# A change to a kernel

A Trainium2 kernel in raw Bass. Each change is traced through the code before it is run; then its result is given, and at the end why.

## The inputs

From the reference program:

~~~python
kernel_name = 'mk_adj_resnorm_d1_adj_r2_06c082'
_drawn_inputs = setup_inputs
def setup_inputs(seed: int=0):
    np.random.seed(seed)
    _w = jnp.asarray
    def _rec_inputs():
        import jax
        import jax.numpy as jnp
        _gk = jax.random.key(seed)
        x = -0.0002928 + 1 * jax.random.normal(jax.random.fold_in(_gk, 1), (8, 2048, 128), jnp.float32)
        _a = jax.random.bernoulli(jax.random.fold_in(_gk, 2), 0.0078125, (8, 2048, 2048))
        _a = jnp.logical_or(_a, jnp.eye(2048, dtype=bool))
        _af = _a.astype(jnp.float32)
        _af = _af * jax.random.uniform(jax.random.fold_in(_gk, 3), (8, 2048, 2048), jnp.float32, 0.05, 1)
        adj = _af
        return (x, adj)
    x, adj = _rec_inputs()
    def _L0_gnn_setup():
        import jax, jax.numpy as jnp
        import numpy as np
        ALPHA = 0.2
        MLP_ALPHA = 0.01
        EPS = 1e-05
        def leaky(x, a):
            return jnp.where(x >= 0, x, a * x)
        key = jax.random.key(seed)
        ks = jax.random.split(key, 12)
        B, N, FIN, FOUT, K = (4, 2048, 128, 128, 64)
        s = 0.05
        return {'h': jax.random.normal(ks[0], (B, N, FIN), jnp.float32), 'adj': jax.random.uniform(ks[1], (B, N, N), jnp.float32), 'W': jax.random.normal(ks[2], (FIN, FOUT), jnp.float32) * s, 'a': jax.random.normal(ks[3], (FOUT, 1), jnp.float32) * s, 'ln_g': jnp.ones((FOUT,), jnp.float32), 'ln_b': jnp.zeros((FOUT,), jnp.float32), 'W1': jax.random.normal(ks[4], (FOUT, FOUT), jnp.float32) * s, 'b1': jnp.zeros((FOUT,), jnp.float32), 'W2': jax.random.normal(ks[5], (FOUT, FOUT), jnp.float32) * s, 'b2': jnp.zeros((FOUT,), jnp.float32), 'W3': jax.random.normal(ks[6], (FOUT, FOUT), jnp.float32) * s, 'b3': jnp.zeros((FOUT,), jnp.float32), 'k': K}
    _L0_gnn_all = _L0_gnn_setup()
    _L0_gnn_in = {k: v for k, v in _L0_gnn_all.items() if k in ('W', 'a', 'ln_g', 'ln_b', 'W1', 'b1', 'W2', 'b2', 'W3', 'b3')}
    del _L0_gnn_all
    return {'x': x, 'adj': adj, 'L0_gnn_W': _L0_gnn_in['W'], 'L0_gnn_a': _L0_gnn_in['a'], 'L0_gnn_ln_g': _L0_gnn_in['ln_g'], 'L0_gnn_ln_b': _L0_gnn_in['ln_b'], 'L0_gnn_W1': _L0_gnn_in['W1'], 'L0_gnn_b1': _L0_gnn_in['b1'], 'L0_gnn_W2': _L0_gnn_in['W2'], 'L0_gnn_b2': _L0_gnn_in['b2'], 'L0_gnn_W3': _L0_gnn_in['W3'], 'L0_gnn_b3': _L0_gnn_in['b3']}
def setup_inputs(seed=0):
    import zlib
    import numpy as np
    out = dict(_drawn_inputs(seed))
    spreads = {'L0_gnn_ln_g': (1.0, 0.2),
     'L0_gnn_ln_b': (0.0, 0.1),
     'L0_gnn_b1': (0.0, 0.1),
     'L0_gnn_b2': (0.0, 0.1),
     'L0_gnn_b3': (0.0, 0.1)}
    factors = {'adj': 6.205, 'L0_gnn_a': 5.857}
    for name, (base, spread) in spreads.items():
        noise = np.random.default_rng([zlib.crc32(name.encode()), seed]).standard_normal(out[name].shape)
        drawn = base * np.exp(spread * noise) if base else spread * noise
        out[name] = jnp.asarray(drawn.astype(out[name].dtype))
    for name, factor in factors.items():
        out[name] = (out[name] * factor).astype(out[name].dtype)
    return out
~~~

## The kernel

This version passes the check below.

~~~python
import concourse.bass as bass
from concourse import mybir
from contextlib import ExitStack
B, N, F, BLK = 8, 2048, 128, 64
P = 128
TG = 4
ROWS = TG * P
GROUPS = B * N // ROWS
GPB = N // ROWS
BG = ROWS // BLK
EPS = 1e-5
SLOPE_E, SLOPE = 0.2, 0.01
FIRST, LAST = -2, GROUPS + 3
LOOP_FROM, LOOP_TO = 6, 30
class Group:
    def __init__(self, i, k):
        self.i, self.k = i, k
    def __add__(self, d):
        return Group(self.i, self.k + d)
    def __sub__(self, d):
        return Group(self.i, self.k - d)
    def real(self):
        return not isinstance(self.i, int) or 0 <= 4 * self.i + self.k < GROUPS
    def ring(self, size):
        return self.k % size
    def batch(self):
        return self.i + self.k // GPB
    def done(self, per=1):
        return self.i * (4 * per) + (self.k + 1) * per
    def dma_done(self, dmas=1):
        return (self.i + self.k // 4 + 1) * (16 * dmas)
def wait(eng, sem, group, per=1):
    if isinstance(group.i, int) and group.done(per) <= 0:
        return
    eng.wait_ge(sem, group.done(per))
def slots(eng, slot, late=0):
    for n in range(FIRST, LOOP_FROM - late):
        slot(Group(0, n))
    with eng.Fori(LOOP_FROM // 4, LOOP_TO // 4) as i:
        for k in range(4):
            slot(Group(i, LOOP_FROM % 4 + k - late))
    for n in range(LOOP_TO - late, LAST + 1):
        slot(Group(0, n))
def program(nc, x, adj, W, a, ln_g, ln_b, W1, b1, W2, b2, W3, b3, out):
    f32, bf16 = mybir.dt.float32, mybir.dt.bfloat16
    ALU, ACT, AX = mybir.AluOpType, mybir.ActivationFunctionType, mybir.AxisListType
    ctx = ExitStack()
    with ctx:
        def sb(name, shape, dt=f32):
            return ctx.enter_context(nc.sbuf_tensor(name, shape, dt))
        def ps(name, shape, dt=f32):
            return ctx.enter_context(nc.psum_tensor(name, shape, dt))
        def sem(name):
            return ctx.enter_context(nc.semaphore(name))
        W_sb, W1_sb, W2_sb, W3_sb = (sb(f"{n}_sb", [P, F]) for n in ("W", "W1", "W2", "W3"))
        a_sb, b1_sb, b2_sb = (sb(f"{n}_sb", [P, 1]) for n in ("a", "b1", "b2"))
        g_bc, b_bc, b3_bc = (sb(f"{n}_bc", [P, F]) for n in ("g", "b", "b3"))
        WT = sb("WT", [P, F])
        WW1 = sb("WW1", [P, F])
        wa_bc = sb("wa_bc", [P, F])
        a_wide = sb("a_wide", [P, P])
        Wc, W3c, b3c = sb("Wc", [P, F]), sb("W3c", [P, F]), sb("b3c", [P, F])
        wmean = sb("wmean", [P, 3])
        ident = sb("ident", [P, P])
        ones_f = sb("ones_f", [P, P])
        ones = sb("ones", [P, P], bf16)
        b3_hi, b3_mid, b3_lo = (sb(f"b3_{n}", [P, F], bf16) for n in ("hi", "mid", "lo"))
        b3_rest, b3_rest2 = sb("b3_rest", [P, F]), sb("b3_rest2", [P, F])
        b3_rows = sb("b3_rows", [P, TG, F], bf16)
        b3_sel = sb("b3_sel", [P, F])
        b3_sel2 = sb("b3_sel2", [P, F])
        eps = sb("eps", [P, 1])
        xt = [sb(f"x{i}", [P, TG, F]) for i in range(4)]
        at = [sb(f"adj{i}", [P, TG, BLK]) for i in range(4)]
        xw = [sb(f"xw{i}", [P, TG, F]) for i in range(2)]
        e_x = [sb(f"e_x{i}", [P, TG]) for i in range(2)]
        e_lk = [sb(f"e_lk{i}", [P, TG]) for i in range(2)]
        score = [sb(f"score{i}", [P, TG, BLK]) for i in range(2)]
        smax = [sb(f"smax{i}", [P, TG]) for i in range(2)]
        prob = [sb(f"prob{i}", [P, TG, BLK]) for i in range(2)]
        psum_ = [sb(f"probsum{i}", [P, TG]) for i in range(2)]
        pinv = [sb(f"probinv{i}", [P, TG]) for i in range(2)]
        pT = [sb(f"pT{i}", [P, TG, 2, BLK]) for i in range(2)]
        sx = [sb(f"sx{i}", [P, ROWS]) for i in range(2)]
        y1 = [sb(f"y1_{i}", [P, ROWS]) for i in range(2)]
        y2 = [sb(f"y2_{i}", [P, ROWS]) for i in range(2)]
        up1 = [sb(f"up1_{i}", [P, ROWS]) for i in range(2)]
        up2 = [sb(f"up2_{i}", [P, ROWS]) for i in range(2)]
        b1_up, b2_up = sb("b1_up", [P, 1]), sb("b2_up", [P, 1])
        b1_s, b2_s, b2_all, b2_wide = sb("b1_s", [P, 1]), sb("b2_s", [P, 1]), sb("b2_all", [P, 1]), sb("b2_wide", [P, P])
        junk = sb("junk", [P, 2, TG, F])
        ssq = [sb(f"ssq{i}", [P, TG]) for i in range(2)]
        u = [sb(f"u{i}", [P, TG, F]) for i in range(4)]
        t1 = [sb(f"t{i}", [P, TG, F]) for i in range(2)]
        r = [sb(f"r{i}", [P, TG, F]) for i in range(2)]
        stats = sb("stats", [P, 2, TG, 6])
        mv = [sb(f"mv{i}", [P, TG, 2]) for i in range(2)]
        o = [sb(f"o{i}", [P, TG, F]) for i in range(4)]
        small = lambda n: [[sb(f"{n}{j}{i}", [P, TG]) for i in range(2)] for j in range(2)]
        var, lnv, y0, y0sq, corr, rstd = (small(n) for n in ("var", "lnv", "y0_", "y0sq", "corr", "rstd"))
        nmr = [sb(f"nmr{i}", [P, TG]) for i in range(2)]
        pt_ps = [ps(f"pt_ps{i}", [P, 512]) for i in range(2)]
        sx_ps, y1_ps, y2_ps = ps("sx_ps", [P, 512]), ps("y1_ps", [P, 512]), ps("y2_ps", [P, 512])
        z_ps = [ps(f"z_ps{i}", [P, TG, F]) for i in range(2)]
        w_loaded = sem("w_loaded")
        const_made = sem("const_made")
        setup_pe = sem("setup_pe")
        setup_dve = sem("setup_dve")
        x_loaded = [sem(f"x_loaded{i}") for i in range(4)]
        adj_loaded = [sem(f"adj_loaded{i}") for i in range(4)]
        stored = [sem(f"stored{i}") for i in range(4)]
        xw_made = sem("xw_made")
        e_summed = sem("e_summed")
        e_made = sem("e_made")
        scaled = sem("scaled")
        max_made = sem("max_made")
        shifted = sem("shifted")
        exp_made = sem("exp_made")
        sum_made = sem("sum_made")
        inv_made = sem("inv_made")
        prob_made = sem("prob_made")
        transposed = sem("transposed")
        pT_made = sem("pT_made")
        sx_done = sem("sx_done")
        sx_made = sem("sx_made")
        l1_done = sem("l1_done")
        up1_made = sem("up1_made")
        up2_made = sem("up2_made")
        y1_made = sem("y1_made")
        l2_done = sem("l2_done")
        y2_made = sem("y2_made")
        z_done = sem("z_done")
        ssq_made = sem("ssq_made")
        u_made = sem("u_made")
        t_made = sem("t_made")
        r_made = sem("r_made")
        stats_made = sem("stats_made")
        mv_made = sem("mv_made")
        var_made, ln_made, y0_made, sq_made, corr_made, rstd_made = (
            [sem(f"{n}{j}") for j in range(2)]
            for n in ("var_made", "ln_made", "y0_made", "sq_made", "corr_made", "rstd_made"))
        nmr_made = sem("nmr_made")
        o_made = sem("o_made")
        x_flat = x.rearrange("b n f -> (b n) f")
        out_flat = out.rearrange("b n f -> (b n) f")
        def rows_of(flat, g):
            return bass.AP(tensor=flat.tensor, offset=g.i * (4 * ROWS * F) + g.k * (ROWS * F),
                           ap=[[F, P], [P * F, TG], [1, F]])
        def blocks_of(g, t):
            step = BLK * (N + 1)
            return bass.AP(tensor=adj.tensor, offset=g.batch() * (N * N) + ((g.k % GPB) * BG + t) * step,
                           ap=[[N, BLK], [2 * step, TG], [1, BLK]])
        def wide(v):
            return v[:, :].rearrange("p (s o) -> p s o", o=1).broadcast_to([P, TG, BLK])
        def each_tile(v):
            return v[:, :].rearrange("p (o f) -> p o f", o=1).broadcast_to([P, TG, F])
        block = ctx.enter_context(nc.Block())
        @block.sync
        def _(sync):
            def load(g):
                if not g.real():
                    return
                wait(sync, sx_done, g - 4)
                wait(sync, u_made, g - 4)
                sync.dma_start(xt[g.ring(4)][:, :, :], rows_of(x_flat, g)).then_inc(x_loaded[g.ring(4)], 16)
                wait(sync, scaled, g - 4)
                for t in range(2):
                    sync.dma_start(at[g.ring(4)][BLK * t:BLK * t + BLK, :, :],
                                   blocks_of(g, t)).then_inc(adj_loaded[g.ring(4)], 16)
            def slot(n):
                load(n + 4)
                g = n - 4
                if g.real():
                    wait(sync, o_made, g)
                    sync.dma_start(rows_of(out_flat, g), o[g.ring(4)][:, :, :]).then_inc(stored[g.ring(4)], 16)
            load(Group(0, 0))
            weights = [(W_sb, W), (a_sb, a), (W1_sb, W1), (W3_sb, W3), (W2_sb, W2)]
            for dst, src in weights:
                sync.dma_start(dst[:, :], src[:, :]).then_inc(w_loaded, 16)
            for dst, src in ((b1_sb, b1), (b2_sb, b2)):
                sync.dma_start(dst[:, :], src.rearrange("(p o) -> p o", o=1)).then_inc(w_loaded, 16)
            for dst, src in ((g_bc, ln_g), (b_bc, ln_b), (b3_bc, b3)):
                sync.dma_start(dst[:, :], src.rearrange("(o f) -> o f", o=1).broadcast_to([P, F])).then_inc(w_loaded, 16)
            load(Group(0, 1))
            slots(sync, slot, late=2)
            for k in range(4):
                sync.wait_ge(stored[k], 16 * (GROUPS // 4))
        @block.gpsimd
        def _(pool):
            pool.memset(ident[:, :], 0.0).then_inc(const_made, 1)
            pool.memset(ones_f[:, :], 1.0).then_inc(const_made, 1)
            pool.wait_ge(const_made, 1)
            pool.affine_select(out=ident[:, :], in_=ident[:, :], compare_op=ALU.not_equal, fill=1.0,
                               base=0, pattern=[[-1, P]], channel_multiplier=1).then_inc(const_made, 1)
            pool.memset(ones[:, :], 1.0).then_inc(const_made, 1)
            pool.memset(eps[:, :], EPS).then_inc(const_made, 1)
            pool.memset(b3_rows[:, :, :], 0.0).then_inc(const_made, 1)
            for i in range(2):
                pool.memset(pT[i][:, :, :, :], 0.0).then_inc(const_made, 1)
            pool.wait_ge(setup_dve, 3)
            def slot(n):
                g = n - 4
                if g.real():
                    wait(pool, r_made, g)
                    if not isinstance(g.i, int) or g.k >= 4:
                        pool.wait_ge(stored[g.ring(4)], (g - 4).dma_done())
                g = n + 1
                if g.real():
                    wait(pool, inv_made, g)
                    wait(pool, exp_made, g)
                    pool.tensor_tensor(prob[g.ring(2)][:, :, :], prob[g.ring(2)][:, :, :],
                                       wide(pinv[g.ring(2)]), ALU.mult).then_inc(prob_made, 1)
                g = n + 2
                if g.real():
                    pool.wait_ge(x_loaded[g.ring(4)], g.dma_done())
                    wait(pool, e_summed, g - 2)
                    pool.tensor_tensor(xw[g.ring(2)][:, :, :], xt[g.ring(4)][:, :, :], each_tile(wa_bc),
                                       ALU.mult).then_inc(xw_made, 1)
                g = n - 4
                if g.real():
                    pool.wait_ge(const_made, 8)
                    wait(pool, rstd_made[1], g)
                    wait(pool, nmr_made, g)
                    for s in range(TG):
                        last = pool.tensor_scalar(o[g.ring(4)][:, s, :], r[g.ring(2)][:, s, :],
                                                  rstd[1][g.ring(2)][:, s:s + 1], nmr[g.ring(2)][:, s:s + 1],
                                                  op0=ALU.mult, op1=ALU.add)
                    last.then_inc(o_made, 1)
                g = n + 2
                if g.real():
                    pool.wait_ge(adj_loaded[g.ring(4)], g.dma_done(2))
                    wait(pool, e_made, g)
                    wait(pool, exp_made, g - 2)
                    pool.tensor_tensor(score[g.ring(2)][:, :, :], at[g.ring(4)][:, :, :],
                                       wide(e_lk[g.ring(2)]), ALU.mult).then_inc(scaled, 1)
                    wait(pool, max_made, g)
                    wait(pool, scaled, g)
                    pool.tensor_tensor(score[g.ring(2)][:, :, :], score[g.ring(2)][:, :, :],
                                       wide(smax[g.ring(2)]), ALU.subtract).then_inc(shifted, 1)
            slots(pool, slot)
        @block.vector
        def _(dve):
            dve.wait_ge(w_loaded, 16 * 10)
            dve.wait_ge(const_made, 8)
            V = nc.vector
            V.tensor_scalar(a_wide[:, :], ones_f[:, :], a_sb[:, 0:1], None, op0=ALU.mult).then_inc(setup_dve, 1)
            dve.wait_ge(setup_pe, 1)
            V.tensor_copy(WT[:, :], sx_ps[:, 0:P]).then_inc(setup_dve, 1)
            dve.wait_ge(setup_pe, 2)
            V.tensor_copy(wa_bc[:, :], y1_ps[:, 0:F]).then_inc(setup_dve, 1)
            dve.wait_ge(setup_pe, 3)
            V.tensor_copy(WW1[:, :], y2_ps[:, 0:F]).then_inc(setup_dve, 1)
            done = 4
            for j, (src, dst) in enumerate(((W_sb, Wc), (W3_sb, W3c), (b3_bc, b3c))):
                V.tensor_reduce(wmean[:, j:j + 1], src[:, :], op=ALU.add, axis=AX.X).then_inc(setup_dve, 1)
                dve.wait_ge(setup_dve, done + 1)
                V.tensor_scalar(wmean[:, j:j + 1], wmean[:, j:j + 1], 1.0 / F, None, op0=ALU.mult).then_inc(setup_dve, 1)
                dve.wait_ge(setup_dve, done + 2)
                V.tensor_scalar(dst[:, :], src[:, :], wmean[:, j:j + 1], None, op0=ALU.subtract).then_inc(setup_dve, 1)
                done += 3
            def then(instruction):
                nonlocal done
                instruction.then_inc(setup_dve, 1)
                done += 1
                dve.wait_ge(setup_dve, done)
            then(V.tensor_scalar(b1_up[:, :], b1_sb[:, :], 1 - SLOPE, None, op0=ALU.mult))
            then(V.tensor_scalar(b1_s[:, :], b1_sb[:, :], SLOPE, None, op0=ALU.mult))
            dve.wait_ge(setup_pe, 4)
            then(V.tensor_tensor(b2_all[:, :], b2_sb[:, :], y1_ps[:, F:F + 1], ALU.add))
            then(V.tensor_scalar(b2_up[:, :], b2_all[:, :], 1 - SLOPE, None, op0=ALU.mult))
            then(V.tensor_scalar(b2_s[:, :], b2_all[:, :], SLOPE, None, op0=ALU.mult))
            then(V.tensor_scalar(b2_wide[:, :], ones_f[:, :], b2_s[:, 0:1], None, op0=ALU.mult))
            dve.wait_ge(setup_pe, 5)
            then(V.tensor_tensor(b3c[:, :], b3c[:, :], y2_ps[:, F:2 * F], ALU.add))
            then(V.tensor_copy(b3_hi[:, :], b3c[:, :]))
            then(V.tensor_tensor(b3_rest[:, :], b3c[:, :], b3_hi[:, :], ALU.subtract))
            then(V.tensor_copy(b3_mid[:, :], b3_rest[:, :]))
            then(V.tensor_tensor(b3_rest2[:, :], b3_rest[:, :], b3_mid[:, :], ALU.subtract))
            then(V.tensor_copy(b3_lo[:, :], b3_rest2[:, :]))
            then(V.tensor_scalar(b3_sel[:, :], b3_hi[:, :], ident[:, 0:1], None, op0=ALU.mult))
            then(V.scalar_tensor_tensor(b3_sel2[:, :], b3_mid[:, :], ident[:, 1:2], b3_sel[:, :], op0=ALU.mult, op1=ALU.add))
            then(V.scalar_tensor_tensor(b3_sel[:, :], b3_lo[:, :], ident[:, 2:3], b3_sel2[:, :], op0=ALU.mult, op1=ALU.add))
            V.tensor_copy(b3_rows[:, :, :], each_tile(b3_sel)).then_inc(setup_dve, 1)
            def newton(j, g, step):
                q = g.ring(2)
                if step == 0:
                    wait(dve, y0_made[j], g)
                    V.tensor_tensor(y0sq[j][q][:, :], y0[j][q][:, :], y0[j][q][:, :], ALU.mult).then_inc(sq_made[j], 1)
                elif step == 1:
                    wait(dve, sq_made[j], g)
                    V.scalar_tensor_tensor(corr[j][q][:, :], y0sq[j][q][:, :], -0.5, var[j][q][:, :],
                                           op0=ALU.mult, op1=ALU.mult).then_inc(corr_made[j], 1)
                else:
                    wait(dve, corr_made[j], g)
                    V.scalar_tensor_tensor(rstd[j][q][:, :], corr[j][q][:, :], 1.5, y0[j][q][:, :],
                                           op0=ALU.add, op1=ALU.mult).then_inc(rstd_made[j], 1)
            def leaky(dst, src_ps, up):
                return V.scalar_tensor_tensor(dst[:, :], src_ps[:, :], SLOPE, up[:, :], op0=ALU.mult, op1=ALU.add)
            def slot(n):
                up, cur, prev, n1, n2 = n + 1, n, n - 1, n - 3, n - 4
                front = n + 2
                if up.real():
                    q = up.ring(2)
                    wait(dve, exp_made, up)
                    V.tensor_reduce(psum_[q][:, :], prob[q][:, :, :], op=ALU.add, axis=AX.X).then_inc(sum_made, 1)
                if n1.real():
                    q = n1.ring(2)
                    wait(dve, ssq_made, n1, TG)
                    V.tensor_scalar(var[0][q][:, :], ssq[q][:, :], 1.0 / F, EPS, op0=ALU.mult,
                                    op1=ALU.add).then_inc(var_made[0], 1)
                    newton(0, n1, 0)
                if up.real():
                    q = up.ring(2)
                    wait(dve, sum_made, up)
                    V.reciprocal(pinv[q][:, :], psum_[q][:, :]).then_inc(inv_made, 1)
                if n1.real():
                    wait(dve, var_made[0], n1)
                    newton(0, n1, 1)
                if n2.real():
                    newton(1, n2, 0)
                if n1.real():
                    newton(0, n1, 2)
                if n2.real():
                    newton(1, n2, 1)
                if cur.real():
                    dve.wait_ge(x_loaded[cur.ring(4)], cur.dma_done())
                    wait(dve, r_made, cur - 4)
                    V.tensor_tensor(u[cur.ring(4)][:, :, :], xt[cur.ring(4)][:, :, :], each_tile(b_bc),
                                    ALU.add).then_inc(u_made, 1)
                if n2.real():
                    newton(1, n2, 2)
                if n1.real():
                    q = n1.ring(2)
                    wait(dve, rstd_made[0], n1)
                    wait(dve, r_made, n1 - 2)
                    for s in range(TG):
                        last = V.scalar_tensor_tensor(t1[q][:, s, :], z_ps[q][:, s, :], rstd[0][q][:, s:s + 1],
                                                      g_bc[:, :], op0=ALU.mult, op1=ALU.mult)
                    last.then_inc(t_made, 1)
                if prev.real():
                    q = prev.ring(2)
                    wait(dve, up2_made, prev)
                    wait(dve, z_done, prev - 2)
                    leaky(y2[q], y2_ps, up2[q]).then_inc(y2_made, 1)
                if n2.real():
                    q = n2.ring(2)
                    wait(dve, rstd_made[1], n2)
                    V.scalar_tensor_tensor(nmr[q][:, :], mv[q][:, :, 0], -1.0, rstd[1][q][:, :],
                                           op0=ALU.mult, op1=ALU.mult).then_inc(nmr_made, 1)
                if n1.real():
                    q = n1.ring(2)
                    wait(dve, t_made, n1)
                    wait(dve, u_made, n1)
                    wait(dve, o_made, n1 - 2)
                    V.tensor_tensor(r[q][:, :, :], t1[q][:, :, :], u[n1.ring(4)][:, :, :], ALU.add).then_inc(r_made, 1)
                if front.real():
                    q = front.ring(2)
                    wait(dve, e_summed, front)
                    wait(dve, scaled, front - 2)
                    V.scalar_tensor_tensor(e_lk[q][:, :], e_x[q][:, :], SLOPE_E, e_x[q][:, :],
                                           op0=ALU.mult, op1=ALU.max).then_inc(e_made, 1)
                if n1.real():
                    q = n1.ring(2)
                    wait(dve, r_made, n1)
                    wait(dve, mv_made, n1 - 2)
                    for s in range(TG):
                        last = V.bn_stats(stats[:, q, s, :], r[q][:, s, :])
                    last.then_inc(stats_made, 1)
                if front.real():
                    q = front.ring(2)
                    wait(dve, scaled, front)
                    wait(dve, shifted, front - 2)
                    V.tensor_reduce(smax[q][:, :], score[q][:, :, :], op=ALU.max, axis=AX.X).then_inc(max_made, 1)
                if cur.real():
                    q = cur.ring(2)
                    wait(dve, up1_made, cur)
                    wait(dve, l2_done, cur - 2)
                    leaky(y1[q], y1_ps, up1[q]).then_inc(y1_made, 1)
                if n1.real():
                    q = n1.ring(2)
                    dve.wait_ge(const_made, 8)
                    wait(dve, stats_made, n1)
                    wait(dve, nmr_made, n1 - 2)
                    for s in range(TG):
                        last = V.bn_aggr(mv[q][:, s, :], stats[:, q, s, :])
                    last.then_inc(mv_made, 1)
                    wait(dve, mv_made, n1)
                    V.tensor_scalar(var[1][q][:, :], mv[q][:, :, 1], EPS, None, op0=ALU.add).then_inc(var_made[1], 1)
            slots(dve, slot)
        @block.scalar
        def _(act):
            S = nc.scalar
            act.preload_act_table_set("natural_log_exp_and_others")
            act.wait_ge(w_loaded, 16 * 10)
            act.wait_ge(const_made, 8)
            act.wait_ge(setup_dve, 19)
            def root(j, g):
                q = g.ring(2)
                wait(act, var_made[j], g)
                S.activation(lnv[j][q][:, :], var[j][q][:, :], ACT.Ln).then_inc(ln_made[j], 1)
            def root_exp(j, g):
                q = g.ring(2)
                wait(act, ln_made[j], g)
                wait(act, rstd_made[j], g - 2)
                S.activation(y0[j][q][:, :], lnv[j][q][:, :], ACT.Exp, scale=-0.5).then_inc(y0_made[j], 1)
            def squares(g, tiles):
                q = g.ring(2)
                wait(act, z_done, g)
                wait(act, var_made[0], g - 2)
                for s in tiles:
                    wait(act, ssq_made, g - 2, TG)
                    S.activation(junk[:, q, s, :], z_ps[q][:, s, :], ACT.Square,
                                 accum_out=ssq[q][:, s:s + 1]).then_inc(ssq_made, 1)
            def slot(n):
                front, up, prev, back, n2 = n + 2, n + 1, n - 1, n - 2, n - 4
                if n2.real():
                    root(1, n2)
                if back.real():
                    squares(back, (0, 1))
                if n2.real():
                    root_exp(1, n2)
                if n.real():
                    q = n.ring(2)
                    wait(act, sx_done, n)
                    wait(act, z_done, n - 2)
                    S.activation(sx[q][:, :], sx_ps[:, :], ACT.Copy).then_inc(sx_made, 1)
                if back.real():
                    squares(back, (2,))
                if prev.real():
                    q = prev.ring(2)
                    wait(act, l2_done, prev)
                    wait(act, y2_made, prev - 2)
                    S.activation(up2[q][:, :], y2_ps[:, :], ACT.Relu, bias=b2_up[:, 0:1],
                                 scale=1 - SLOPE).then_inc(up2_made, 1)
                if up.real():
                    q = up.ring(2)
                    wait(act, transposed, up)
                    wait(act, sx_done, up - 2)
                    for half in range(2):
                        for t in range(2):
                            last = S.activation(
                                pT[q][BLK * t:BLK * t + BLK, half:TG:2, t, :],
                                pt_ps[q][BLK * half:BLK * half + BLK, 0:2 * P].rearrange(
                                    "p (h t i) -> p h t i", h=2, t=2)[:, :, t, :], ACT.Copy)
                    last.then_inc(pT_made, 1)
                if front.real():
                    q = front.ring(2)
                    wait(act, xw_made, front)
                    wait(act, e_made, front - 2)
                    for s in range(TG):
                        last = S.activation(xw[q][:, s, :], xw[q][:, s, :], ACT.Identity, accum_out=e_x[q][:, s:s + 1])
                    last.then_inc(e_summed, 1)
                if n.real():
                    q = n.ring(2)
                    wait(act, l1_done, n)
                    wait(act, y1_made, n - 2)
                    S.activation(up1[q][:, :], y1_ps[:, :], ACT.Relu, bias=b1_up[:, 0:1],
                                 scale=1 - SLOPE).then_inc(up1_made, 1)
                if back.real():
                    squares(back, (3,))
                    q = back.ring(2)
                    wait(act, ssq_made, back, TG)
                    S.activation(lnv[0][q][:, :], ssq[q][:, :], ACT.Ln, scale=1.0 / F, bias=eps[:, 0:1]).then_inc(ln_made[0], 1)
                if front.real():
                    q = front.ring(2)
                    wait(act, shifted, front)
                    wait(act, transposed, front - 2)
                    S.activation(prob[q][:, :, :], score[q][:, :, :], ACT.Exp).then_inc(exp_made, 1)
                if back.real():
                    root_exp(0, back)
            slots(act, slot)
        @block.tensor
        def _(pe):
            T = nc.tensor
            pe.wait_ge(w_loaded, 16 * 10)
            pe.wait_ge(const_made, 3)
            T.transpose(sx_ps[:, 0:P], W_sb[:, :], ident[:, :]).then_inc(setup_pe, 1)
            pe.wait_ge(setup_dve, 2)
            T.matmul(y1_ps[:, 0:F], a_wide[:, :], WT[:, :], start=True, stop=True).then_inc(setup_pe, 1)
            T.matmul(y2_ps[:, 0:F], WT[:, :], W1_sb[:, :], start=True, stop=True).then_inc(setup_pe, 1)
            pe.wait_ge(setup_dve, 15)
            T.matmul(y1_ps[:, F:F + 1], W2_sb[:, :], b1_s[:, :], start=True, stop=True).then_inc(setup_pe, 1)
            pe.wait_ge(setup_dve, 19)
            T.matmul(y2_ps[:, F:2 * F], b2_wide[:, :], W3c[:, :], start=True, stop=True).then_inc(setup_pe, 1)
            def layer(out_ps, weights, rhs):
                return T.matmul(out_ps[:, :], weights[:, :], rhs[:, :], start=True, stop=True)
            def slot(n):
                up, prev = n + 1, n - 1
                if n.real():
                    q = n.ring(2)
                    wait(pe, pT_made, n)
                    pe.wait_ge(x_loaded[n.ring(4)], n.dma_done())
                    wait(pe, sx_made, n - 1)
                    if isinstance(n.i, int) and n.k == 0:
                        pe.wait_ge(setup_dve, 29)
                    for s in range(TG):
                        last = T.matmul(sx_ps[:, s * P:(s + 1) * P], xt[n.ring(4)][:, s, :],
                                        pT[q][:, s, :, :].rearrange("p t i -> p (t i)"), start=True, stop=True)
                    last.then_inc(sx_done, 1)
                if prev.real():
                    wait(pe, y1_made, prev)
                    wait(pe, y2_made, prev - 1)
                    layer(y2_ps, W2_sb, y1[prev.ring(2)]).then_inc(l2_done, 1)
                if up.real():
                    q = up.ring(2)
                    wait(pe, prob_made, up)
                    wait(pe, pT_made, up - 2)
                    for h in range(2):
                        last = T.transpose(pt_ps[q][:, h * P:(h + 1) * P],
                                           prob[q][:, 2 * h:2 * h + 2, :].rearrange("p t j -> p (t j)"), ident[:, :])
                    last.then_inc(transposed, 1)
                if n.real():
                    wait(pe, sx_made, n)
                    wait(pe, y1_made, n - 1)
                    layer(y1_ps, WW1, sx[n.ring(2)]).then_inc(l1_done, 1)
                if prev.real():
                    q = prev.ring(2)
                    wait(pe, t_made, prev - 2)
                    T.matmul(z_ps[q][:, :, :].rearrange("p s f -> p (s f)"), ones[:, :],
                             b3_rows[:, :, :].rearrange("p s f -> p (s f)"), start=True, stop=False)
                    for s in range(TG):
                        T.matmul(z_ps[q][:, s, :], sx[q][:, s * P:(s + 1) * P], Wc[:, :], start=False, stop=False)
                    wait(pe, y2_made, prev)
                    for s in range(TG):
                        last = T.matmul(z_ps[q][:, s, :], y2[q][:, s * P:(s + 1) * P], W3c[:, :], start=False,
                                        stop=s == TG - 1)
                    last.then_inc(z_done, 1)
            slots(pe, slot)
_NAMES = ["x", "adj"] + ["L0_gnn_" + n for n in ("W", "a", "ln_g", "ln_b", "W1", "b1", "W2", "b2", "W3", "b3")]
def kernel(**inputs):
    import numpy as np
    import concourse.bacc as bacc
    from concourse.bass_utils import run_bass_kernel_spmd
    nc = bacc.Bacc("TRN2", target_bir_lowering=False, num_devices=1)
    arrays, args = {}, []
    for name in _NAMES:
        array = np.ascontiguousarray(inputs[name])
        arrays[f"in_{name}"] = array
        args.append(nc.dram_tensor(f"in_{name}", array.shape, mybir.dt.from_np(array.dtype), kind="ExternalInput").ap())
    args.append(nc.dram_tensor("out", (B, N, F), mybir.dt.float32, kind="ExternalOutput").ap())
    program(nc, *args)
    done = run_bass_kernel_spmd(nc, [arrays], core_ids=[0])
    return done.results[0]["out"]
~~~

## The check

Each version is built for the chip and then run in the instruction-level simulator with its race detector on. The run must end, and the outputs must be finite and agree with the reference within bounds. A version can fail by a data race, a semaphore race, a deadlock, NaN or inf, wrong values, a read of memory that it has not written, or a refusal by the build. The simulator fills memory that was never written with NaN and refuses most reads of bytes that still belong to an earlier tile. The race detector takes semaphore waits and drains, with what follows from them, as order. Queue order serves between TensorE's matmuls and transposes, except in the row-tile case below; on another engine it does not order a compute instruction's write after an earlier compute instruction's read, whatever the distance. It also counts as data races, when nothing orders them, two engines on one PSUM bank and 32-partition quadrant, reads included; two matmuls from different row tiles of one tiling mode into one bank and quadrant; and two Pool instructions in which different Q7 cores both read or both write the same 16 partitions, the cores being counted from each operand's start partition. A wait on an engine's compute instruction covers its earlier compute instructions. Most reads of SBUF or PSUM bytes last written under another tensor's name are refused, padding included.

## Change 1, to the kernel above

~~~diff
--- before.py
+++ after.py
@@ -10,8 +10,8 @@
 BG = ROWS // BLK
 EPS = 1e-5
 SLOPE_E, SLOPE = 0.2, 0.01
-FIRST, LAST = -2, GROUPS + 3
-LOOP_FROM, LOOP_TO = 6, 30
+FIRST, LAST = -3, GROUPS + 3
+LOOP_FROM, LOOP_TO = 5, 29
 class Group:
     def __init__(self, i, k):
         self.i, self.k = i, k
@@ -181,8 +181,7 @@
                 sync.dma_start(dst[:, :], src.rearrange("(p o) -> p o", o=1)).then_inc(w_loaded, 16)
             for dst, src in ((g_bc, ln_g), (b_bc, ln_b), (b3_bc, b3)):
                 sync.dma_start(dst[:, :], src.rearrange("(o f) -> o f", o=1).broadcast_to([P, F])).then_inc(w_loaded, 16)
-            load(Group(0, 1))
-            slots(sync, slot, late=2)
+            slots(sync, slot, late=1)
             for k in range(4):
                 sync.wait_ge(stored[k], 16 * (GROUPS // 4))
         @block.gpsimd
@@ -212,31 +211,33 @@
                                        wide(pinv[g.ring(2)]), ALU.mult).then_inc(prob_made, 1)
                 g = n + 2
                 if g.real():
-                    pool.wait_ge(x_loaded[g.ring(4)], g.dma_done())
-                    wait(pool, e_summed, g - 2)
-                    pool.tensor_tensor(xw[g.ring(2)][:, :, :], xt[g.ring(4)][:, :, :], each_tile(wa_bc),
-                                       ALU.mult).then_inc(xw_made, 1)
-                g = n - 4
-                if g.real():
-                    pool.wait_ge(const_made, 8)
-                    wait(pool, rstd_made[1], g)
-                    wait(pool, nmr_made, g)
-                    for s in range(TG):
-                        last = pool.tensor_scalar(o[g.ring(4)][:, s, :], r[g.ring(2)][:, s, :],
-                                                  rstd[1][g.ring(2)][:, s:s + 1], nmr[g.ring(2)][:, s:s + 1],
-                                                  op0=ALU.mult, op1=ALU.add)
-                    last.then_inc(o_made, 1)
-                g = n + 2
-                if g.real():
                     pool.wait_ge(adj_loaded[g.ring(4)], g.dma_done(2))
                     wait(pool, e_made, g)
                     wait(pool, exp_made, g - 2)
                     pool.tensor_tensor(score[g.ring(2)][:, :, :], at[g.ring(4)][:, :, :],
                                        wide(e_lk[g.ring(2)]), ALU.mult).then_inc(scaled, 1)
+                g = n + 3
+                if g.real():
+                    pool.wait_ge(x_loaded[g.ring(4)], g.dma_done())
+                    wait(pool, e_summed, g - 2)
+                    pool.tensor_tensor(xw[g.ring(2)][:, :, :], xt[g.ring(4)][:, :, :], each_tile(wa_bc),
+                                       ALU.mult).then_inc(xw_made, 1)
+                g = n + 2
+                if g.real():
                     wait(pool, max_made, g)
                     wait(pool, scaled, g)
                     pool.tensor_tensor(score[g.ring(2)][:, :, :], score[g.ring(2)][:, :, :],
                                        wide(smax[g.ring(2)]), ALU.subtract).then_inc(shifted, 1)
+                g = n - 4
+                if g.real():
+                    pool.wait_ge(const_made, 8)
+                    wait(pool, rstd_made[1], g)
+                    wait(pool, nmr_made, g)
+                    for s in range(TG):
+                        last = pool.tensor_scalar(o[g.ring(4)][:, s, :], r[g.ring(2)][:, s, :],
+                                                  rstd[1][g.ring(2)][:, s:s + 1], nmr[g.ring(2)][:, s:s + 1],
+                                                  op0=ALU.mult, op1=ALU.add)
+                    last.then_inc(o_made, 1)
             slots(pool, slot)
         @block.vector
         def _(dve):
@@ -298,7 +299,7 @@
                 return V.scalar_tensor_tensor(dst[:, :], src_ps[:, :], SLOPE, up[:, :], op0=ALU.mult, op1=ALU.add)
             def slot(n):
                 up, cur, prev, n1, n2 = n + 1, n, n - 1, n - 3, n - 4
-                front = n + 2
+                front, ahead = n + 2, n + 3
                 if up.real():
                     q = up.ring(2)
                     wait(dve, exp_made, up)
@@ -353,12 +354,6 @@
                     wait(dve, u_made, n1)
                     wait(dve, o_made, n1 - 2)
                     V.tensor_tensor(r[q][:, :, :], t1[q][:, :, :], u[n1.ring(4)][:, :, :], ALU.add).then_inc(r_made, 1)
-                if front.real():
-                    q = front.ring(2)
-                    wait(dve, e_summed, front)
-                    wait(dve, scaled, front - 2)
-                    V.scalar_tensor_tensor(e_lk[q][:, :], e_x[q][:, :], SLOPE_E, e_x[q][:, :],
-                                           op0=ALU.mult, op1=ALU.max).then_inc(e_made, 1)
                 if n1.real():
                     q = n1.ring(2)
                     wait(dve, r_made, n1)
@@ -376,6 +371,12 @@
                     wait(dve, up1_made, cur)
                     wait(dve, l2_done, cur - 2)
                     leaky(y1[q], y1_ps, up1[q]).then_inc(y1_made, 1)
+                if ahead.real():
+                    q = ahead.ring(2)
+                    wait(dve, e_summed, ahead)
+                    wait(dve, scaled, ahead - 2)
+                    V.scalar_tensor_tensor(e_lk[q][:, :], e_x[q][:, :], SLOPE_E, e_x[q][:, :],
+                                           op0=ALU.mult, op1=ALU.max).then_inc(e_made, 1)
                 if n1.real():
                     q = n1.ring(2)
                     dve.wait_ge(const_made, 8)
@@ -401,7 +402,8 @@
             def root_exp(j, g):
                 q = g.ring(2)
                 wait(act, ln_made[j], g)
-                wait(act, rstd_made[j], g - 2)
+                if j == 0:
+                    wait(act, rstd_made[j], g - 2)
                 S.activation(y0[j][q][:, :], lnv[j][q][:, :], ACT.Exp, scale=-0.5).then_inc(y0_made[j], 1)
             def squares(g, tiles):
                 q = g.ring(2)
@@ -443,10 +445,11 @@
                                 pt_ps[q][BLK * half:BLK * half + BLK, 0:2 * P].rearrange(
                                     "p (h t i) -> p h t i", h=2, t=2)[:, :, t, :], ACT.Copy)
                     last.then_inc(pT_made, 1)
-                if front.real():
-                    q = front.ring(2)
-                    wait(act, xw_made, front)
-                    wait(act, e_made, front - 2)
+                ahead = n + 3
+                if ahead.real():
+                    q = ahead.ring(2)
+                    wait(act, xw_made, ahead)
+                    wait(act, e_made, ahead - 2)
                     for s in range(TG):
                         last = S.activation(xw[q][:, s, :], xw[q][:, s, :], ACT.Identity, accum_out=e_x[q][:, s:s + 1])
                     last.then_inc(e_summed, 1)
~~~

### Trace

1. The hunks in order.
 - Constants: `FIRST` becomes -3, and the loop bounds 6, 30 become 5, 29. This touches every engine's slot walk.
 - Sync: the explicit `load(Group(0, 1))` is removed and `late=2` becomes `late=1`.
 - Pool: the order becomes prob(n+1), score multiply(n+2), xw(n+3), subtract(n+2), o(n-4). Buffers are `xw`, `score` and `o`; semaphores are `xw_made`, `scaled`, `shifted` and `o_made`.
 - DVE: `e_lk` moves from front (n+2) before bn_stats to ahead (n+3) after y1.
 - ACT: `root_exp` keeps the `rstd_made` wait only for j=0, and the accumulate pass over `xw` moves to n+3.

2. Loop arithmetic. `LOOP_FROM // 4` = 1 and `LOOP_TO // 4` = 7, so i runs 1..6, which is 24 trips. With late=0, k' = 5%4 + k = 1..4, so slots are 4i+1..4i+4, or 5..28. The prologue is -3..4 and the epilogue 29..35. Coverage is complete.
 For sync, late=1: prologue -3..3, loop k' = 0..3 giving 4..27, epilogue 28..35. This is complete too.

3. Group methods inside the loop. `done` = 4i+k+1 is right for any k. `dma_done` = (i + k//4 + 1)·16 uses floor division, so k=-3 gives i-1, as it should. `batch` = i + k//4 is right because GPB = 4. `blocks_of` uses k%4, and `rows_of` is linear.
 `real()` returns True in the loop. Slots 5..28 reach n+3 ≤ 31 and n-4 ≥ 1, all real. Sync slots 4..27 load 8..31 and store 0..23, all real.
 Is any wait in the loop non-positive? The smallest reference is about n-6 (n2-2), done(-1) = 0 at slot 5, which is trivially met. `mv_made` n1-2 at slot 5 is group 0. `o_made` n1-2 is group 0. `stored` (g-4) for Pool at slot 5: g=1 and g-4=-3, so `dma_done` = (1 + (-7)//4 + 1)·16, where k = 1-4-4 = -7 and -7//4 = -2, giving 0. Slot 8 has g=4, k=0, i=1, so g-4 has k=-4: (1-1+1)·16 = 16, correct. In the epilogue k≥4 holds. In the prologue slot 4 has g=0 and no wait, which is right.

4. Sync startup. `load(0)` is issued, then the weights, then slot -3 loads group 1, slot -2 loads 2, and so on. Slot -3 calls `load(n + 4)` = load(1), which replaces the removed call. Slot 3 loads 7, and slot 4 loads 8 while storing group 0. No group is skipped or doubled.
 Slot 0 loads 4: it waits `sx_done` 0, `u_made` 0 and `scaled` 0. Slot n loads n+4, then stores n-4. Loading n+4 waits for `sx_done`(n) and `u_made`(n), both in compute slot n. Storing n-4 waits for `o_made`(n-4), in Pool slot n. The next question is whether compute slot n needs a later load.

5. Deadlock test in steady state, starting with Pool slot n.
 - prob(n+1) needs `inv_made`(n+1), early in DVE slot n, and `exp_made`(n+1), in ACT slot n-1.
 - score multiply(n+2) needs adj(n+2), `e_made`(n+2) from DVE slot n-1, and `exp_made`(n) from ACT slot n-2.
 - xw(n+3) needs x(n+3), loaded in sync slot n-1, and `e_summed`(n+1) from ACT slot n-2. The load of n+3 needs `sx_done`(n-1) and `u_made`(n-1), from slot n-1.
 - subtract(n+2) needs `max_made`(n+2), in DVE slot n.
 - o(n-4) needs `rstd_made[1]` and `nmr_made` of n-4, in DVE slot n.
 The Pool slot opens with `r_made`(n-4), made in DVE slot n-1.

6. DVE slot n. psum(n+1) needs exp(n+1), ACT slot n-1. newton(1,n-4) needs `y0_made[1]`(n-4), early in ACT slot n. u(n) needs x(n). y2(n-1) needs up2(n-1), ACT slot n, after sx(n), which needs `sx_done`(n).
 `nmr` then r(n-3), which waits `o_made`(n-5), Pool slot n-1. smax(n+2) needs `scaled`(n+2), Pool slot n before xw. y1(n) needs up1(n), ACT slot n, after the `e_summed`(n+3) pass. That pass needs `xw_made`(n+3), which Pool does before the subtract, so it does not need DVE's later work.
 e_lk(n+3) after y1 needs `e_summed`(n+3), which ACT does before up1, and `scaled`(n+1), done in Pool slot n-1.

7. ACT slot n. root(1,n-4) needs `var_made[1]`(n-4), DVE slot n-1. squares(n-2) need `z_done`(n-2), PE slot n-1. PE slot n-1's z needs y2(n-2), DVE slot n-1. sx(n) needs PE slot n, whose `pT_made`(n) is ACT slot n-1.
 up2(n-1) needs `l2_done`(n-1), PE slot n, which needs y1(n-1) from DVE slot n-1. pT(n+1) needs transpose(n+1), hence `prob_made`(n+1) from Pool slot n, hence `inv_made`. The accumulate pass needs `xw_made`(n+3), which sits behind `adj_loaded`(n+2), `e_made`(n+2) and x(n+3), all earlier.
 up1(n) needs `l1_done`(n), PE slot n, following transpose. exp(n+2) needs `shifted`(n+2), which needs smax from DVE slot n. smax precedes y1 and e_lk, so nothing circles back.
 Its `e_made`(n+1) wait is DVE slot n-2.

8. Startup, where FIRST matters. Slot -3: Pool does xw(0), since n+3=0 is real and n+2=-1 is not. ACT sums 0 and DVE makes e_lk(0). Slot -2: multiply(0), xw(1), smax(0), subtract(0), exp(0). Slot -1: prob(0), multiply(1), xw(2). All of groups 0, 1 and 2 get their xw.
 Pool waits `setup_dve` 3 before `wa_bc`, and ACT waits 19, while PE needs 19 from DVE's straight setup and setup 5 precedes DVE's slots. The setup chain does not involve Pool slots beyond `const_made`.
 `pe.wait_ge(setup_dve, 29)` at slot n.k==0: setup counts 4+9=13, then 15 `then` calls reach 28, and the final copy makes 29. That holds, and the slot 0 condition still lies in the prologue.
 The end: slot 29..35 take ahead 32 and above as unreal.

9. The buffers of the shifted chain, ring 2.
 - `xw`(g) is overwritten after `e_summed`(g-2), and that increment covers ACT's earlier tile reads.
 - `e_x`(g) by ACT waits `e_made`(g-2), the only reader.
 - `e_lk`(g) by DVE waits `scaled`(g-2), the only reader.
 - `score`(g) multiply waits `exp_made`(g-2), ACT's read. smax's earlier read of it precedes `shifted`, which precedes exp.
 - smax(g) write waits `shifted`(g-2).
 - `xt`: Pool's read of x(g) is freed for the load of g+4 through `sx_done`(g) and `u_made`(g). `sx_done`(g) follows pT, transpose, prob, exp, shifted, scaled, `e_made`, `e_summed`, `xw_made`(g). The chain closes on semaphores.

10. Which order did the removed `rstd_made[1]`(g-2) wait supply? `y0[1][q]` of g-2 is read by DVE in newton steps 0 and 2; ACT's rewrite for g must follow both.
 ACT root_exp(1, g) waits `ln_made[1]`(g), after `var_made[1]`(g). DVE increments that in slot g+3, after its wait on `mv_made`(g), whose bn_aggr waited `nmr_made`(g-2). `nmr`(g-2) was issued after DVE's wait on `rstd_made[1]`(g-2). So `var_made[1]`(g) implies rstd(g-2) complete, and ACT has waited on it.
 `lnv[1]`(g) overwrites the read by root_exp(1,g-2) on ACT itself: `var_made[1]`(g) ⇒ `rstd_made`(g-2) ⇒ `y0_made`(g-2), in the root's own wait before the write. `var[1]`(g) is written after `mv_made`(g) ⇒ `nmr_made`(g-2) ⇒ corr read and Ln read done.

11. Did Pool's reorder lose order on `o`, `r` or `rstd`? `o`(g) still follows the `stored` wait at the top of the slot. `r`(g) rewrite waits `o_made`(g-2). `nmr`(g) has no explicit wait on `o_made`(g-2); its slot is g+4, and earlier r(g+1) in slot g+4 comes after nmr. But r(g) in slot g+3 waited `o_made`(g-2), before nmr(g). The same covers rstd[1](g), in slot g+4. This order is unchanged.
 `prob` in place waits inv, and ACT's exp(g) waits `transposed`(g-2).

12. Other pairs exposed by moving `e_lk`. DVE no longer waits `e_summed` between r and bn_stats. bn_stats has its own `r_made` and `mv_made`(n1-2) waits. `u`(cur) waits `r_made`(cur-4). y1 waits up1(cur), after `l1_done`, and `l2_done`(cur-2).
 ACT's `up1`(n) waits `y1_made`(n-2). `lnv[0]`, by ACT Ln for back, must follow root_exp(0, back-2): squares wait `var_made[0]`(back-2), which orders ssq only. root_exp(0,back-2)'s read of lnv[0] precedes `y0_made[0]`(back-2), which DVE waits before rstd and t(back-2). ACT at slot n waited `z_done`(back), whose PE wait is `t_made`(back-2); closed.

13. Race on semaphores: each has a single incrementing engine. `adj_loaded[k]` takes two DMAs and is waited at 32 multiples; the next pair waits `scaled`(g-4), after Pool's full wait. `x_loaded` reload comes after users waited. `stored[k]`: the store of g+4 follows `o_made`(g+4), after Pool's `stored` wait. The loop-trip change preserves these values. No new operand form, buffer or engine appears, so legality and space are untouched.

14. Weighing. No deadlock cycle was found: the risky spot is ACT's sum of group n+3 ahead of up1(n), closed by Pool doing xw before the subtract. The riskiest new access is ACT's unguarded rewrite of `y0[1]`, closed by `wait(dve, nmr_made, n1 - 2)` ahead of `var_made[1]`. The forecast is a pass.

Verdict before the run: it passes the check (chance of passing: 88 in 100).

### Result

The version passed the check.

## Why change 1 passed

A near version failed with a data race:

~~~text
RaceCondition: Single-core race (core 0)
WRITE(x1) without proper synchronization with prior op WRITE(x1) that updates x_loaded1 to 16, but this WRITE only waited on x_loaded1 >= 0. Both are SDMA packets (numbered per (queue, engine) ring, over the whole run, in the order their producers registered them): prior is packets on HWDGE queue of SP (qSPDynamicHW) engines 0,1,2,3,4,5,6,7,8,9,10,11,12,13,14,15 (#13 on engine 0); current is packets on HWDGE queue of SP (qSPDynamicHW) engines 0,1,2,3,4,5,6,7,8,9,10,11,12,13,14,15 (#16 on engine 0): same ring (engine 0), but no packet from #13 up to (not including) #16 carries DMB or WB, and a  [cut]
[cut]
~~~

From that version to this one:

~~~diff
--- before.py
+++ after.py
@@ -182,6 +182,5 @@
             for dst, src in ((g_bc, ln_g), (b_bc, ln_b), (b3_bc, b3)):
                 sync.dma_start(dst[:, :], src.rearrange("(o f) -> o f", o=1).broadcast_to([P, F])).then_inc(w_loaded, 16)
-            load(Group(0, 1))
-            slots(sync, slot, late=2)
+            slots(sync, slot, late=1)
             for k in range(4):
                 sync.wait_ge(stored[k], 16 * (GROUPS // 4))
~~~

With `FIRST` at -3, the sync walk starts one slot earlier. Slot -3 calls `load(n + 4)`, which is group 1. The place most likely to break was the hand-written prefetch: it had to go in the same change.

The near version kept `load(Group(0, 1))`. Group 1 was therefore loaded twice into `x1`, and `wait(sync, sx_done, g - 4)` and `wait(sync, u_made, g - 4)` return early for group -3. The message names that pair: a second WRITE(x1) that "only waited on x_loaded1 >= 0". Its #13 and #16 fit if each DMA counts once on engine 0: three DMAs for group 0 and ten weight loads precede the explicit load, whose x and two adj DMAs precede slot -3's. The Trainium skill's DMA page says the same: one queue does not order two DMAs' writes.

Before the change, `FIRST` was -2, so slot -2 began at group 2 and the explicit load was the only one of group 1.

`late=1` matters too. With `late=2` the loop's first slot is 4 + 1 - 2 = 3. There `real()` is true for a loop group, so group -1 would be stored at offset -65536. Not run: the race came first. Now the loop starts at slot 4 and stores group 0.

On a chip. No chip run of this version is shown, and a pass in the simulator leaves that open.

The trace in hindsight. The forecast was right. Step 4 decided it: slot -3's `load(n + 4)` "replaces the removed call" and "No group is skipped or doubled". Step 3 covered `late=1` by listing sync slots 4..27 with stores 0..23.

Step 2 is false in "which is 24 trips": i takes the six values 1..6, so the loop makes six trips of four slots, 24 slots in all; its slot ranges are right.

Step 3 is false in "The smallest reference is about n-6 (n2-2)". The change drops the `n2 - 2` wait for j=1, so the lowest group passed to `wait` in the loop is n-5 (`n1 - 2`), group 0 at slot 5. The Pool's `stored` wait reaches n-8, which the same step then works out correctly as 0 and 16.

The pass settles, in the simulator, the doubts over the dropped `rstd_made[1]` wait and a cycle through `xw_made`.

To carry over. When a change starts a software pipeline a slot earlier, list which groups the prologue now loads, remove hand-written prefetches of those groups, and recompute each engine's first loop slot, since `real()` accepts every group inside the loop.
